# A change to a kernel

A Trainium2 kernel in raw Bass for eight cores. Each change is traced through the code before it is run; then its result is given, and at the end why.

## The inputs

From the reference program:

~~~python
kernel_name = 'mk_seq_postln_d1_jaxref_1024_fb30e6'
def setup_inputs(seed: int = 0):
    np.random.seed(seed)
    _w = jnp.asarray
    def _L0_attn_setup():
        import jax, jax.numpy as jnp
        import numpy as np
        D_MODEL = 1024
        D_STATE = 16
        D_CONV = 4
        EXPAND = 2
        D_INNER = D_MODEL * EXPAND
        B, L = (2, 1024)
        key = jax.random.key(seed)
        ks = jax.random.split(key, 8)
        x = jax.random.normal(ks[0], (B, L, D_MODEL), dtype=jnp.float32)
        W_in = jax.random.normal(ks[1], (2 * D_INNER, D_MODEL), dtype=jnp.float32) / np.sqrt(D_MODEL)
        conv_w = jax.random.normal(ks[2], (D_INNER, 1, D_CONV), dtype=jnp.float32) / np.sqrt(D_CONV)
        conv_b = jnp.zeros((D_INNER,), dtype=jnp.float32)
        W_x = jax.random.normal(ks[3], (2 * D_STATE + 1, D_INNER), dtype=jnp.float32) / np.sqrt(D_INNER)
        w_dt = jax.random.normal(ks[4], (D_INNER,), dtype=jnp.float32) * 0.01
        dt_init = jnp.exp(jax.random.uniform(ks[5], (D_INNER,)) * (np.log(0.1) - np.log(0.001)) + np.log(0.001))
        b_dt = jnp.log(jnp.expm1(dt_init))
        A_log = jnp.log(jnp.broadcast_to(jnp.arange(1, D_STATE + 1, dtype=jnp.float32), (D_INNER, D_STATE)))
        D_param = jnp.ones((D_INNER,), dtype=jnp.float32)
        W_out = jax.random.normal(ks[6], (D_MODEL, D_INNER), dtype=jnp.float32) / np.sqrt(D_INNER)
        return {'x': x, 'W_in': W_in, 'conv_w': conv_w, 'conv_b': conv_b, 'W_x': W_x, 'w_dt': w_dt, 'b_dt': b_dt, 'A_log': A_log, 'D_param': D_param, 'W_out': W_out}
    _L0_attn_in = _L0_attn_setup()
    def _L0_ffn_setup():
        import jax, jax.numpy as jnp
        import numpy as np
        LORA_DIM = 16
        LORA_TOKEN_INDEX = 1
        B, S, D, H = (4, 2048, 1024, 4096)
        key = jax.random.key(seed)
        ks = jax.random.split(key, 6)
        x = jax.random.normal(ks[0], (B, S, D), dtype=jnp.float32)
        W1 = jax.random.normal(ks[1], (H, D), dtype=jnp.float32) * 0.02
        b1 = jnp.zeros((H,), dtype=jnp.float32)
        W2 = jax.random.normal(ks[2], (D, H), dtype=jnp.float32) * 0.02
        b2 = jnp.zeros((D,), dtype=jnp.float32)
        scale = jnp.asarray(0.001, dtype=jnp.float32)
        return {'x': x, 'W1': W1, 'b1': b1, 'W2': W2, 'b2': b2, 'scale': scale}
    _L0_ffn_in = _L0_ffn_setup()
    _d = {
        "L0_attn_x": _L0_attn_in["x"],
        "L0_attn_W_in": _L0_attn_in["W_in"],
        "L0_attn_conv_w": _L0_attn_in["conv_w"],
        "L0_attn_conv_b": _L0_attn_in["conv_b"],
        "L0_attn_W_x": _L0_attn_in["W_x"],
        "L0_attn_w_dt": _L0_attn_in["w_dt"],
        "L0_attn_b_dt": _L0_attn_in["b_dt"],
        "L0_attn_A_log": _L0_attn_in["A_log"],
        "L0_attn_D_param": _L0_attn_in["D_param"],
        "L0_attn_W_out": _L0_attn_in["W_out"],
        "L0_ffn_W1": _L0_ffn_in["W1"],
        "L0_ffn_b1": _L0_ffn_in["b1"],
        "L0_ffn_W2": _L0_ffn_in["W2"],
        "L0_ffn_b2": _L0_ffn_in["b2"],
        "L0_ffn_scale": _L0_ffn_in["scale"],
    }
    _x0 = _d["L0_attn_x"]
    _d["L0_attn_x"] = jax.random.normal(jax.random.fold_in(jax.random.key(seed), 1), (16, 2048, 1024), dtype=_x0.dtype)
    del _x0
    return _d
~~~

## The kernel

This version passes the check below. Parts that the changes do not touch are left out, as marked.

~~~python
import collections
import numpy as np
import concourse.bass as bass
import concourse.mybir as mybir
from concourse.bass_utils import run_bass_kernel_spmd
F32 = mybir.dt.float32
FP16 = mybir.dt.float16
BF16 = mybir.dt.bfloat16
AF = mybir.ActivationFunctionType
OP = mybir.AluOpType
P = 128
B_LOC = 2
L = 2048
DM = 1024
DIN = 2048
NST = 16
H = 4096
T = 512
TH = 256
NC = B_LOC * L // T
CPS = L // T
NDT = DIN // P
NKD = DM // P
NP = 8
G = NC * NDT
CS = NDT * NP
# ... lines 27 to 38 stand in the diff
def x_slots(c, j):
# ... lines 40 to 84 stand in the diff
    pool = collections.defaultdict(list)
    for c in range(NC):
        for j in range(NDT):
            s1, s2 = x_slots(c, j)
            pe[s1].append(("X1", c, j))
            pe[s2].append(("X2", c, j))
            pool[s1].append(("CD", c, j))
            act[s1 + 1].append(("X1", c, j))
            pool[s1 + 1].append(("HALO", c, j))
            act[s2 + 1].append(("X2", c, j))
        b14 = (c - 1) * CS + 14 * NP
# ... lines 96 to 100 left out
        pe[b14 + 6].append(("PR3", c))
        act[b14 + 7].append(("PR3", c))
        for k in range(NP):
            pool[b14 + NP + k + 1].append(("DP", c, k))
# ... lines 105 to 112 stand in the diff
        act[(g - 1) * NP + 6].append(("VT", g))
        pool[g * NP + 2].append(("DD", g))
        if (g // NDT) % CPS < CPS - 1:
            for q in range(4):
                pool[g * NP + 2 * q + 2].insert(0, ("STATE", g, q))
# ... lines 118 to 127 stand in the diff
                pool[s + 2].append(("RB",) + it[:4])
            elif it[0] == "F2" and it[4] == 3:
                act[s + 1].append(it)
                pool[s + 2].append(("RB",) + it[:4])
            elif it[0] == "F1" and it[3] % 2 == 1:
                act[s + 1].append(it)
            elif it[0] == "ST":
# ... lines 135 to 140 left out
                if it[3] == 1 and it[2] == 0 and it[1] % CPS == 0:
# ... lines 142 to 144 left out
            elif it[0] == "UT":
                act[s + 1].append(it)
                pool[s + 1].append(("SU",) + it[1:])
            elif it[0] == "T2" and it[3] == 1:
                act[s + 1].append(it)
            elif it[0] in ("LRA", "LRB"):
                act[s + 1].append(it)
                if it[0] == "LRB":
                    pool[s + 2].append(("E2", it[1]))
    return pe, act, pool
def place_casts(pe, pool):
    order = [(s, tile) for s in sorted(pe) for it in pe[s] for tile, _ in tiles_of(it)]
    n_direct = next(i for i, (s, tile) in enumerate(order) if s >= CS)
    first = -CS - 1
# ... lines 159 to 183 left out
        for it in act[s]:
# ... lines 185 to 193 left out
        for it in pe[s]:
# ... lines 195 to 222 left out
def stream(pe, of):
    order, gone, at, n = [], [], {}, 0
    for s in sorted(pe):
        for it in pe[s]:
# ... lines 227 to 236 left out
def build_nc():
# ... lines 238 to 240 left out
    prm_in = nc.dram_tensor("prm", [P, N_PRM], F32, kind="ExternalInput").ap()
# ... lines 242 to 244 left out
    xt_scr = nc.dram_tensor("xt_scr", [NC, P, NKD * T], BF16, kind="Internal").ap()
    w_scr = nc.dram_tensor("w_scr", [N_TILES, P, 1024], BF16, kind="Internal").ap()
    c_scr = nc.dram_tensor("c_scr", [2, NST, T], BF16, kind="Internal").ap()
    pe_at, act_at, pool_at = plan()
    n_direct = place_casts(pe_at, pool_at)
    bank_of = banks(pe_at, act_at)
    w_order, w_gone, w_at = stream(pe_at, bank_of)
# ... lines 252 to 258 left out
    s_cast = {}
    for s in pool_at:
        for it in pool_at[s]:
            if it[0] in ("CAST", "XCAST"):
                s_cast[it[:2]] = nc.alloc_semaphore(f"s_{it[0].lower()}{it[1]}")
    s_wld = [nc.alloc_semaphore(f"s_wld{j}") for j in range(NW)]
    s_wfirst = [nc.alloc_semaphore(f"s_wfirst{j}") for j in range(NW)]
    s_xfirst = [nc.alloc_semaphore(f"s_xfirst{j}") for j in range(2)]
    s_wused = nc.alloc_semaphore("s_wused")
    s_xld = [nc.alloc_semaphore(f"s_xld{j}") for j in range(2)]
    s_full = [nc.alloc_semaphore(f"s_full{j}") for j in range(3)]
    s_empty = [nc.alloc_semaphore(f"s_empty{j}") for j in range(3)]
    s_dbx = nc.alloc_semaphore("s_dbx")
    s_yq = nc.alloc_semaphore("s_yq")
# ... lines 273 to 276 left out
    s_edt = nc.alloc_semaphore("s_edt")
    s_delta = nc.alloc_semaphore("s_delta")
    s_da = nc.alloc_semaphore("s_da")
    s_resid = nc.alloc_semaphore("s_resid")
    s_lnv = nc.alloc_semaphore("s_lnv")
    s_rstd = nc.alloc_semaphore("s_rstd")
# ... lines 283 to 285 left out
    s_v = nc.alloc_semaphore("s_v")
# ... lines 287 to 290 left out
    s_m2 = nc.alloc_semaphore("s_m2")
    s_var = nc.alloc_semaphore("s_var")
    s_sub = nc.alloc_semaphore("s_sub")
    s_norm = nc.alloc_semaphore("s_norm")
    s_lt = nc.alloc_semaphore("s_lt")
    s_su = nc.alloc_semaphore("s_su")
    s_e2 = nc.alloc_semaphore("s_e2")
    s_out = [nc.alloc_semaphore(f"s_out{h}") for h in range(2)]
# ... lines 299 to 308 stand in the diff
        return (b * (CPS - 1) + kc) * NDT * 4 + dt * 4 + q + 1
    cst = nc.alloc_sbuf_tensor("cst_sb", [P, N_CST], BF16)
    prm = nc.alloc_sbuf_tensor("prm_sb", [P, N_PRM], F32)
    xT = [nc.alloc_sbuf_tensor(f"xT{j}", [P, NKD * T], BF16) for j in range(2)]
    xpre = [nc.alloc_sbuf_tensor(f"xpre{j}", [P, 4 + T], BF16) for j in range(2)]
# ... lines 314 to 320 stand in the diff
    bt = nc.alloc_sbuf_tensor("bt", [P, 4 * 2 * NST], BF16)
    dp = nc.alloc_sbuf_tensor("dp", [P, NP * 1024], BF16)
    crep = nc.alloc_sbuf_tensor("crep", [P, NST * T], BF16)
    delta = [nc.alloc_sbuf_tensor(f"delta{j}", [P, T], F32) for j in range(2)]
    vv = nc.alloc_sbuf_tensor("vv", [P, T], BF16)
    vt = [nc.alloc_sbuf_tensor(f"vt{j}", [P, T], BF16) for j in range(2)]
    da = nc.alloc_sbuf_tensor("da", [P, NDA * T], FP16)
# ... lines 328 to 341 stand in the diff
    lt2 = nc.alloc_sbuf_tensor("lt2", [P, 32 * 16], BF16)
    ltrow = nc.alloc_sbuf_tensor("ltrow", [16, DM], BF16)
# ... lines 344 to 350 stand in the diff
    ps_y = nc.alloc_psum_tensor("ps_y", [P, T], F32)
    ps_f = [nc.alloc_psum_tensor(f"ps_f{j}", [P, 512], F32) for j in range(3)]
    ident = cst[:, K_ID:K_ID + P]
# ... lines 354 to 363 stand in the diff
        sy.dma_start(out=prm[:], in_=prm_in).then_inc(s_prm, 16)
        cast_seen = set()
# ... lines 366 to 383 stand in the diff
                    sy.wait_ge(s_full[j], n)
                else:
                    sy.wait_ge(s_wused, n)
            to = wr[:, (i % NW) * 1024:(i % NW + 1) * 1024]
            if isinstance(tile, tuple):
                _, c, h, u = tile
                if c < 2 and h == 0 and u == 0:
                    sy.wait_ge(s_cast[("XCAST", c)], 16)
                src = xt_scr[c].rearrange("p (k t) -> p k t", k=NKD)
                sy.dma_start(out=to[:, 0:512].rearrange("p (k t) -> p k t", k=2),
                             in_=src[:, 2 * u:2 * u + 2, h * TH:(h + 1) * TH]).then_inc(s_wld[i % NW], 16)
            else:
                group = tile - tile % 4 if tile < T_DT else T_DT
                if group not in cast_seen:
                    cast_seen.add(group)
                    sy.wait_ge(s_cast[("CAST", group)], 16)
                sy.dma_start(out=to, in_=w_scr[tile]).then_inc(s_wld[i % NW], 16)
        for h in range(2):
            sy.wait_ge(s_out[h], 16 * NC)
    def tensor_program(t):
        def weights(it, k):
            i = w_at[it] + k
            if i < n_direct:
                t.wait_ge(s_wfirst[i % NW], 16 * (i // NW + 1))
            else:
                before = len(range(i % NW, n_direct, NW))
                t.wait_ge(s_wld[i % NW], 16 * (i // NW + 1 - before))
            return wr[:, (i % NW) * 1024:(i % NW + 1) * 1024]
        def bank(key):
            j, n = bank_of[key]
# ... lines 414 to 416 left out
        def full(key):
            return s_full[bank_of[key][0]]
        def products(s):
            g, k = divmod(s, NP)
            c, dt = divmod(g, NDT)
# ... lines 422 to 431 left out
                             start=True, stop=True)
            i.then_inc(s_dbx, 1)
        def sum_states(g, q):
            if q == 0:
# ... lines 436 to 442 stand in the diff
                at = ((qi % NHM) * 4 + n) * T
                i = t.matmul(ps_y[:], ident, hm[:, at:at + T], start=False, stop=(q == 3 and n == 3))
            i.then_inc(s_yq, 1)
        def in_proj(it, c):
# ... lines 447 to 453 stand in the diff
                i = t.matmul(ps[:], w[:, k * P:(k + 1) * P], xT[c % 2][:, k * T:(k + 1) * T],
                             start=(k == 0), stop=(k == NKD - 1))
            i.then_inc(full(it), 1)
# ... lines 457 to 466 left out
        def dt_rows(it):
            _, c = it
            ps = bank(it)
            t.wait_ge(*emptied(("X2", c, NDT - 1)))
# ... lines 471 to 477 stand in the diff
            i.then_inc(full(it), 1)
        def bc_rows(it):
            _, c = it
# ... lines 481 to 487 stand in the diff
            ps = bank(it)
            t.wait_ge(*emptied(("PR2", c)))
            for tb in range(4):
# ... lines 491 to 493 left out
        def v_cols(it):
            _, g = it
            ps = bank(it)
            t.wait_ge(s_v, g + 1)
            for tb in range(4):
                i = t.matmul(ps[:, tb * P:(tb + 1) * P], vv[:, tb * P:(tb + 1) * P], ident,
                             start=True, stop=True)
            i.then_inc(full(it), 1)
        def out_proj(it):
            _, c, h, u, k = it
            ps = bank(it[:4]) if k == 0 else ps_f[bank_of[it[:4]][0]]
            if u == 0 and k == 0 and h == 0:
                t.wait_ge(s_y, c * NDT + NDT - 1)
            for e in range(2):
                w = weights(it, e)
                for kt in range(8):
# ... lines 510 to 516 stand in the diff
                w = weights(it, 2)
                t.matmul(ps[:], ident, w[:, 0:512], start=False, stop=True).then_inc(full(it[:4]), 1)
        def stats(it):
            _, c, h, k = it
            ps = bank(it)
            t.wait_ge(s_rb, n_resid("OUT" if k == 1 else "F2", c, h, 3))
            t.wait_ge(*emptied(("OUT" if k == 1 else "F2", c, h, 3)))
            for e, src in enumerate((y1, sq)):
                for q in range(NKD):
                    i = t.matmul(ps[:, e * TH:(e + 1) * TH], ones, half(src, h, q),
                                 start=(e == 0 and q == 0), stop=(e == 1 and q == NKD - 1))
            i.then_inc(full(it), 1)
        def lora_u(it):
            _, c, h = it
            ps = bank(it)
            t.wait_ge(s_norm, n_st(c, h, 1) * 2)
            if h == 0 and c % CPS == 0:
                t.wait_ge(s_lt, c // CPS + 1)
            for k in range(NKD):
                i = t.matmul(ps[0:16, 0:TH], ltS[:, k * 16:(k + 1) * 16], half(y1, h, k),
                             start=(k == 0), stop=(k == NKD - 1))
            i.then_inc(full(it), 1)
        def lora_rows(it):
            _, b = it
            t.wait_ge(s_lt, b + 1)
            for e, key in enumerate((it, ("LRA2", b))):
                ps = bank(key)
# ... lines 544 to 547 left out
                i.then_inc(full(key), 1)
# ... lines 549 to 556 left out
        def up_proj(it):
            _, c, h, u = it
            ps = bank(it)
            if u == 0:
                t.wait_ge(s_norm, n_st(c, h, 1) * 2)
            for e in range(2):
                w = weights(it, e)
                for k in range(NKD):
# ... lines 565 to 567 left out
            if u % 2 == 1:
                if u == 1:
                    t.wait_ge(s_su, 2 * c + h + 1)
                    if h == 0 and c % CPS == 0:
                        t.wait_ge(*emptied(("LRA2", c // CPS)))
                for v in (u - 1, u):
                    key = ("F1", c, h, v)
                    for e in range(2):
                        m = 2 * v + e
                        i = t.matmul(ps_f[bank_of[key][0]][:, e * TH:(e + 1) * TH],
# ... lines 578 to 580 left out
                    i.then_inc(full(key), 1)
        def lora_t(it):
            _, c, h, k = it
# ... lines 584 to 590 stand in the diff
        def down_proj(it):
            _, c, h, u, k = it
            ps = bank(it[:4]) if k == 0 else ps_f[bank_of[it[:4]][0]]
            if u == 0:
                t.wait_ge(*emptied(("F1", c, h, 4 * k + 3)))
            for e in range(2):
# ... lines 597 to 603 stand in the diff
                if u == 0:
                    t.wait_ge(*emptied(("T2", c, h)))
                    if h == 0 and c % CPS == 0:
                        t.wait_ge(s_e2, c // CPS + 1)
# ... lines 608 to 616 left out
        for s in range(S0, S1):
            if 0 <= s < G * NP:
                products(s)
            g, k = divmod(s, NP)
# ... lines 621 to 624 left out
            for it in pe_at.get(s, ()):
                kind = it[0]
                if kind == "X1":
                    in_proj(it, it[1])
                elif kind == "Z":
# ... lines 630 to 644 left out
                elif kind == "UT":
                    lora_u(it)
                elif kind == "LRA":
                    lora_rows(it)
                elif kind == "LRB":
                    lora_cols(it)
                elif kind == "F1":
                    up_proj(it)
                elif kind == "T2":
                    lora_t(it)
                elif kind == "F2":
                    down_proj(it)
    def scalar_program(s_):
        def bank(key):
            j, n = bank_of[key]
            s_.wait_ge(s_full[j], n + 1)
            return ps_f[j]
        def free(key):
            return s_empty[bank_of[key][0]]
        def xpre_copy(it):
# ... lines 665 to 667 left out
                s_.wait_ge(s_halo, n - 1)
            s_.copy(xpre[n % 2][:, 4:4 + T], ps[:]).then_inc(free(it), 1)
        def xc_silu(it):
# ... lines 671 to 679 stand in the diff
            ps = bank(it)
            if g >= NZ:
                s_.wait_ge(s_y, g - NZ + 1)
            s_.activation(zs[:, (g % NZ) * T:(g % NZ + 1) * T], ps[:], AF.Silu).then_inc(free(it), 1)
        def rows_copy(it):
            s_.copy(dtrep[:], bank(it)[:]).then_inc(free(it), 1)
        def bc_copy(it):
# ... lines 687 to 690 left out
            s_.copy(bc[:], ps[0:32, :]).then_inc(free(it), 1)
# ... lines 692 to 697 left out
        def bt_copy(it):
# ... lines 699 to 702 left out
            s_.copy(bt[:], ps[:, 0:4 * 2 * NST]).then_inc(free(it), 1)
        def delta_exp(g):
            c, dt = divmod(g, NDT)
# ... lines 706 to 709 left out
            s_.activation(delta[g % 2][:], dtrep[:], AF.Exp, bias=prm[:, C_BDT + dt:C_BDT + dt + 1],
                          scale=prm[:, C_WDT + dt:C_WDT + dt + 1]).then_inc(s_edt, 1)
        def delta_ln(g):
            s_.wait_ge(s_edt, g + 1)
            s_.activation(delta[g % 2][:], delta[g % 2][:], AF.Ln, bias=1.0).then_inc(s_delta, 1)
        def decays(s):
# ... lines 716 to 719 left out
            for n in range(2):
                e = 2 * s + n
                if e >= NDA:
                    s_.wait_ge(s_scan, e - NDA + 1)
                s_.activation(da[:, (e % NDA) * T:(e % NDA + 1) * T], delta[g % 2][:], AF.Exp,
                              scale=a_col(dt, 2 * k + n)).then_inc(s_da, 1)
        def vt_copy(it):
            _, g = it
            s_.copy(vt[g % 2][:], bank(it)[:]).then_inc(free(it), 1)
        def resid_copy(it):
            kind, c, h, u = it[:4]
            ps = bank(it[:4])
            if kind == "OUT" and u == 0 and c > 0:
                s_.wait_ge(s_out[h], 16 * c)
            at = slice(2 * u * TH, (2 * u + 2) * TH)
            s_.copy(rr[h][:, at], ps[:]).then_inc(s_resid, 1)
            s_.activation(sq[h][:, at], ps[:], AF.Square).then_inc(free(it[:4]), 1)
        def stats_copy(it):
# ... lines 738 to 741 left out
                s_.wait_ge(s_sub, 2 * (n - 1))
            s_.copy(stt[:], ps[:]).then_inc(free(it), 1)
        def rstd_of(it):
# ... lines 745 to 759 stand in the diff
            _, b = it
            s_.copy(ltrow[:, 0:512], bank(it)[0:16, :]).then_inc(free(it), 1)
            s_.copy(ltrow[:, 512:1024], bank(("LRA2", b))[0:16, :]).then_inc(free(("LRA2", b)), 1)
# ... lines 763 to 778 stand in the diff
            _, c, h, _k = it
            ps = bank(it[:3])
            s_.activation(su2[0:16, :], ps[0:16, 0:TH], AF.Copy,
                          scale=prm[0:16, C_SCL:C_SCL + 1]).then_inc(free(it[:3]), 1)
        def store(it):
            _, c, h = it
            s_.wait_ge(s_norm, 2 * n_st(c, h, 2))
            b, kc = divmod(c, CPS)
            at = kc * T + h * TH
            s_.dma_start(out=out_hbm[b].rearrange("(q p) t -> p q t", p=P)[:, :, at:at + TH],
                         in_=rr[h][:].rearrange("p (q t) -> p q t", q=NKD)).then_inc(s_out[h], 16)
        s_.wait_ge(s_prm, 16)
        s_.activation(prm[:, 0:256], prm[:, 0:256], AF.Exp).then_inc(s_expa, 1)
        s_.wait_ge(s_setup, N_SETUP)
        for s in range(S0, S1):
            its = act_at.get(s, ())
            for it in its:
                kind = it[0]
                if kind == "X1":
# ... lines 798 to 840 left out
    def vector_program(v):
        def scan(s, n):
# ... lines 843 to 845 left out
            st = 2 * (k % 2) + n
            if n == 0:
                v.wait_ge(s_dbx, s + 1)
                if k % 2 == 0 and qi >= 2:
                    gp, qp = divmod(qi - 2, 4)
                    if (gp // NDT) % CPS < CPS - 1:
# ... lines 852 to 855 left out
            first = 0.0
            if c % CPS > 0:
                if n == 0 and k % 2 == 0:
                    v.wait_ge(s_state, n_state(g - NDT, k // 2))
                at = dt * NST + 2 * k + n
                first = state[:, at:at + 1]
            at = ((qi % 2) * 4 + st) * T
            v.tensor_tensor_scan(hq[:, at:at + T], da[:, (e % NDA) * T:(e % NDA + 1) * T],
                                 ps_dbx[s % 2][:, n:2 * T:2], first, OP.mult, OP.add).then_inc(s_scan, 1)
        def times_c(qi):
            g, q = divmod(qi, 4)
# ... lines 867 to 869 left out
            if qi >= NHM:
                v.wait_ge(s_yq, qi - NHM + 1)
            v.tensor_tensor(hm[:, (qi % NHM) * 4 * T:(qi % NHM + 1) * 4 * T],
# ... lines 873 to 884 stand in the diff
            if s < G * NP:
                scan(s, 0)
            if s >= 2 and s % 2 == 0 and s <= G * NP:
# ... lines 888 to 892 left out
    def gpsimd_program(p):
        def setup():
            p.wait_ge(s_expa, 1)
            p.tensor_scalar(prm[:, 0:256], prm[:, 0:256], -1.0, None, OP.mult).then_inc(s_setup, 1)
            p.tensor_scalar(msk1[:], prm[0:16, C_M1:C_M1 + 4], prm[0:16, C_SCL:C_SCL + 1], None,
                            OP.mult).then_inc(s_setup, 1)
            p.memset(ltS[:], 0.0).then_inc(s_setup, 1)
            p.memset(lt2[:], 0.0).then_inc(s_setup, 1)
            p.memset(su2[:], 1.0).then_inc(s_setup, 1)
            p.wait_ge(s_setup, N_SETUP)
        def x_cast(it):
            p.dma_start(out=xt_scr[it[1]], in_=xt_in[it[1]]).then_inc(s_cast[it], 16)
        def x_first(it):
            _, c = it
            p.dma_start(out=xT[c][:], in_=xt_in[c]).then_inc(s_xfirst[c], 16)
        def w_first(it):
            _, i = it
            if i >= NW:
                j, n = w_gone[i - NW]
                if j < 3:
                    p.wait_ge(s_full[j], n)
                else:
                    p.wait_ge(s_wused, n)
            p.dma_start(out=wr[:, (i % NW) * 1024:(i % NW + 1) * 1024],
                        in_=wts_in[w_order[i]]).then_inc(s_wfirst[i % NW], 16)
        def w_cast(it):
            _, i, n = it
            p.dma_start(out=w_scr[i:i + n].rearrange("a p e -> (a p) e"),
                        in_=wts_in[i:i + n].rearrange("a p e -> (a p) e")).then_inc(s_cast[it[:2]], 16)
        def halo_cols(it):
            _, c, j = it
            n = c * NDT + j
            p.wait_ge(*emptied(("X1", c, j)))
            if c % CPS < CPS - 1:
                p.tensor_copy(halo[c % 2][:, j * 4:j * 4 + 3], xpre[n % 2][:, T + 1:T + 4])
            if c % CPS == 0:
# ... lines 929 to 932 left out
        def conv_diag(it):
            _, c, j = it
            n = c * NDT + j
            if n >= 2:
                p.wait_ge(*emptied(("X2",) + divmod(n - 2, NDT)))
            w = prm[:, C_CWD + j * 5:C_CWD + j * 5 + 4]
            p.tensor_tensor(cdiag[n % 2][:].rearrange("p (k e) -> p k e", k=4),
                            ident.unsqueeze(1).broadcast_to([P, 4, P]),
                            w.unsqueeze(2).broadcast_to([P, 4, P]), OP.mult).then_inc(s_cd, 1)
        def d_diag(it):
            _, g = it
            j = g % NDT
            if g >= 2:
                p.wait_ge(s_yq, 4 * (g - 2) + 1)
            p.tensor_scalar(ddiag[g % 2][:], ident, prm[:, C_CWD + j * 5 + 4:C_CWD + j * 5 + 5], None,
                            OP.mult).then_inc(s_dd, 1)
        def v_tile(it):
            _, g = it
            p.wait_ge(s_delta, g + 1)
# ... lines 952 to 958 stand in the diff
            if c > 0:
                p.wait_ge(s_dbx, (c * NDT - 1) * NP + k + 1)
            b = bt[:].rearrange("p (a n) -> p a n", a=4)[:, :, 2 * k:2 * k + 2]
            p.tensor_tensor(dp[:, k * 1024:(k + 1) * 1024].rearrange("p (a t n) -> p a t n", a=4, n=2),
                            ident.unsqueeze(1).unsqueeze(3).broadcast_to([P, 4, P, 2]),
                            b.unsqueeze(2).broadcast_to([P, 4, P, 2]), OP.mult).then_inc(s_dp, 1)
        def c_spread(it):
# ... lines 966 to 969 left out
            p.dma_start(out=crep[:, q * 4 * T:(q + 1) * 4 * T].rearrange("p (n t) -> p n t", n=4),
                        in_=c_scr[c % 2][4 * q:4 * q + 4].unsqueeze(0).broadcast_to([P, 4, T])
                        ).then_inc(s_crep[q], 16)
        def keep_state(it):
            _, g, q = it
            qi = 4 * g + q
            at = (g % NDT) * NST + 4 * q
            p.tensor_copy(state[:, at:at + 4],
                          hq[:, (qi % 2) * 4 * T:(qi % 2 + 1) * 4 * T]
                          .rearrange("p (n t) -> p n t", n=4)[:, :, T - 1]).then_inc(s_state, 1)
        def resid_cast(it):
            _, kind, c, h, u = it
            p.wait_ge(s_resid, n_resid(kind, c, h, u))
            at = slice(2 * u * TH, (2 * u + 2) * TH)
            p.tensor_copy(y1[h][:, at], rr[h][:, at]).then_inc(s_rb, 1)
        def variance(it):
            _, c, h, k = it
# ... lines 987 to 996 stand in the diff
            _, c, h, k, e = it
            p.wait_ge(s_rb, n_resid("OUT" if k == 1 else "F2", c, h, 3))
            p.tensor_tensor(quarter(rr[h], e), quarter(rr[h], e),
                            stt[:, 0:TH].unsqueeze(1).broadcast_to([P, 4, TH]),
                            OP.subtract).then_inc(s_sub, 1)
        def times_rstd(it):
            _, c, h, k, e = it
            n = n_st(c, h, k)
            p.wait_ge(s_rstd, n)
            p.wait_ge(s_sub, 2 * n)
            p.tensor_tensor(quarter(y1[h] if k == 1 else rr[h], e), quarter(rr[h], e),
                            rstd[:].unsqueeze(1).broadcast_to([P, 4, TH]), OP.mult).then_inc(s_norm, 1)
        def lora_tokens(it):
            _, c = it
            p.wait_ge(s_norm, 2 * n_st(c, 0, 1))
            y = y1[0][:].rearrange("p (k t) -> p k t", k=NKD)
            p.tensor_copy(ltT[:].rearrange("p (k t) -> p k t", k=NKD), y[:, :, 1:17])
            p.tensor_copy(ltS[:].rearrange("p (k t) -> p k t", k=NKD)[:, :, 0:8:2], y[:, :, 2:10:2])
            for q in range(4):
                i = p.tensor_copy(lt2[:].rearrange("p (k t) -> p k t", k=32)[:, q * 8:(q + 1) * 8,
# ... lines 1017 to 1019 left out
        def lora_scale(it):
            _, c, h = it
            p.wait_ge(*emptied(("UT", c, h)))
            p.tensor_tensor(su[:].rearrange("p (k t) -> p k t", k=4),
                            ut[:].unsqueeze(1).broadcast_to([16, 4, TH]),
                            msk1[:].unsqueeze(2).broadcast_to([16, 4, TH]), OP.mult).then_inc(s_su, 1)
        def lora_even(it):
            _, b = it
# ... lines 1028 to 1034 stand in the diff
        for s in range(S0, S1):
            if s == S0 + 1:
                setup()
                p.wait_ge(s_cst, 16)
            if s % 2 == 0 and 2 <= s <= G * NP:
                p.wait_ge(s_hm, s // 2)
            for it in pool_at.get(s, ()):
# ... lines 1042 to 1085 left out
def kernel(L0_attn_x, L0_attn_W_in, L0_attn_conv_w, L0_attn_conv_b, L0_attn_W_x,
# ... lines 1087 to 1102 left out
    prm = np.zeros((P, N_PRM), dtype=np.float32)
# ... lines 1104 to 1134 left out
~~~

## The check

Each version is built for the chip and then run in the instruction-level simulator with its race detector on. The run must end, and the outputs must be finite and agree with the reference within bounds. A version can fail by a data race, a semaphore race, a deadlock, NaN or inf, wrong values, a read of memory that it has not written, or a refusal by the build. The simulator fills memory that was never written with NaN and refuses most reads of bytes that still belong to an earlier tile.

## Change 1, to the kernel above

~~~diff
--- before.py
+++ after.py
@@ -27,12 +27,12 @@
 EPS = 1e-5
 N_SETUP = 5
 T_X, T_Z, T_WO, T_W1, T_W2, T_DT, N_TILES = 0, 16, 32, 48, 80, 112, 114
-NW = 8
-NXC = 20
-NY = 20
+NW = 7
+NR = 40
 NZ = 3
-NDA = 11
-NHM = 3
+NDA = 9
+NHM = 2
+NH = 52
 C_ALOG, C_WDT, C_BDT, C_CB, C_CWD, C_B1, C_SCL, C_EPS, C_M1, C_M2, N_PRM = \
     0, 256, 272, 288, 304, 384, 416, 417, 418, 422, 426
 K_ID, K_ONE, K_SEL, K_WX, N_CST = 0, 128, 256, 320, 832
@@ -40,45 +40,70 @@
     base = (c - 1) * CS
     if c == 0:
         return base + 6 * j, base + 6 * j + 7
-    if c == 1:
-        dt = [1, 1, 2, 3, 4, 4, 5, 6, 7, 7, 8, 9, 10, 10, 11, 12][j]
-        first = base + dt * NP
-        return (first + 3, first + 6) if j in (1, 5, 9, 13) else (first, first + 2)
-    if j < 4:
-        first = base + (j // 2) * NP
-        return (first, first + 2) if j % 2 == 0 else (first + 3, first + 6)
-    first = base + (j - 2) * NP
-    return first, first + 2
+    dt = [1, 2, 3, 4, 5, 6, 7, 8, 9, 10, 11, 11, 12, 12, 13, 13][j]
+    first = base + dt * NP
+    return (first + 4, first + 7) if j in (11, 13, 15) else (first, first + 3)
+def post_items(c):
+    out = [[[("OUT", c, h, u, k) for k in range(2)] for u in range(4)] for h in range(2)]
+    up = [[[("F1", c, h, u), ("F1", c, h, u + 1)] for u in range(0, 16, 2)] for h in range(2)]
+    def down(cc, h):
+        return [[("F2", cc, h, u, k) if cc >= 0 else ("GAP",) for k in range(4)] for u in range(4)]
+    def t2(cc, h):
+        return [("T2", cc, h, k) if cc >= 0 else ("GAP",) for k in range(2)]
+    def st(cc, h, k):
+        return [("ST", cc, h, k) if cc >= 0 else ("GAP",)]
+    def lora(kind):
+        return [(kind, c // CPS)] if c % CPS == 0 else []
+    o0, o1 = out
+    u0, u1 = up
+    d0, d1 = down(c, 0), down(c, 1)
+    if c == NC - 1:
+        its = o0[0] + o0[1] + o0[2] + o0[3] + o1[0]
+        its += st(c, 0, 1) + o1[1] + o1[2] + o1[3] + [("UT", c, 0)] + u0[0] + u0[1] + st(c, 1, 1)
+        its += sum(u0[2:], []) + t2(c, 0) + d0[0][:2] + [("UT", c, 1)] + d0[0][2:] + sum(d0[1:], [])
+        its += u1[0] + st(c, 0, 2) + sum(u1[1:], []) + t2(c, 1) + sum(d1, [])
+        return its + [("GAP",)] * 3 + st(c, 1, 2)
+    old = down(c - 1, 1)
+    its = t2(c - 1, 1) + old[0] + o0[0] + o0[1] + o0[2] + o0[3]
+    its += old[1][:2] + st(c, 0, 1) + old[1][2:] + old[2] + lora("LRA") + [("UT", c, 0)]
+    its += u0[0] + old[3] + lora("LRB") + u0[1] + st(c - 1, 1, 2) + u0[2] + u0[3] + u0[4] + u0[5] + o1[0]
+    its += u0[6] + o1[1] + u0[7] + o1[2] + o1[3]
+    its += t2(c, 0) + d0[0][:2] + st(c, 1, 1) + d0[0][2:] + d0[1] + [("UT", c, 1)]
+    its += u1[0] + d0[2] + u1[1] + u1[2] + u1[3] + d0[3] + u1[4] + u1[5] + u1[6] + st(c, 0, 2) + u1[7]
+    if c == NC - 2:
+        its += t2(c, 1) + sum(d1, []) + [("GAP",)] * 2 + st(c, 1, 2)
+    return its
 def post_slots(c):
     base = (c + 1) * CS
     if c == NC - 1:
         return [base + 6 + k for k in range(120)]
-    at = [base + p for p in (5, 6, 7)] + [base + NP + p for p in (1, 3, 4, 5, 7)]
-    for dt in range(2, 14):
-        at += [base + dt * NP + p for p in (1, 3, 4, 5, 6, 7)]
-    at += [base + 14 * NP + p for p in (0, 1, 2, 5, 6, 7)]
-    at += [base + 15 * NP + p for p in range(8)]
+    if c == NC - 2:
+        return [base + k for k in range(-1, CS + 6) if k % NP != 3]
+    at = []
+    for dt in range(NDT):
+        use = (1, 2, 4, 5, 6, 7)
+        if dt == 0:
+            use = (0, 1, 2, 4, 5, 6, 7)
+        elif dt in (11, 12, 13):
+            use = (1, 2, 5, 6, 7)
+        elif dt == 14:
+            use = (0, 1, 2, 5, 6, 7)
+        elif dt == 15:
+            use = (0, 1, 2, 4, 5, 6, 7)
+        at += [base + dt * NP + p for p in use]
     return at
-def post_items(c):
-    its = []
-    out0 = [("OUT", c, 0, u, k) for u in range(4) for k in range(2)]
-    out1 = [("OUT", c, 1, u, k) for u in range(4) for k in range(2)]
-    f1 = [[("F1", c, h, u) for u in range(16)] for h in range(2)]
-    its += out0[:3]
-    if c > 0:
-        its += [("ST", c - 1, 1, 2)]
-    its += out0[3:] + out1[:2] + [("ST", c, 0, 1)] + out1[2:]
-    if c % CPS == 0:
-        its += [("LRA", c // CPS), ("LRB", c // CPS)]
-    for h in range(2):
-        its += [("UT", c, h)] + f1[h][:4]
-        its += [("ST", c, 1, 1)] if h == 0 else [("ST", c, 0, 2)]
-        its += f1[h][4:]
-        its += [("T2", c, h, 0), ("T2", c, h, 1)]
-        its += [("F2", c, h, u, k) for u in range(4) for k in range(4)]
-    if c == NC - 1:
-        its += [("GAP",)] * 3 + [("ST", c, 1, 2)]
-    return its
+def place(at, its):
+    placed, n = [], 0
+    for it in its:
+        if it[0] == "F1" and it[3] % 2 == 0:
+            while not (at[n] % NP in (1, 4, 6) and at[n + 1] == at[n] + 1):
+                n += 1
+        if it[0] != "GAP":
+            placed.append((at[n], it))
+        assert it[0] != "OUT" or at[n] >= (it[1] + 1) * CS + 5, (at[n], it)
+        if it[0] not in ("ST", "UT"):
+            n += 1
+    return placed
 def plan():
     pe = collections.defaultdict(list)
     act = collections.defaultdict(list)
@@ -105,8 +130,8 @@
         for q in range(4):
             pool[b14 + NP + 2 * q + 3].append(("CREP", c, q))
     for g in range(G):
-        pe[(g - 1) * NP + 2].append(("Z", g))
-        act[(g - 1) * NP + 3].append(("Z", g))
+        pe[(g - 1) * NP + 3].append(("Z", g))
+        act[(g - 1) * NP + 4].append(("Z", g))
         act[(g - 1) * NP + 1].append(("DEL", g))
         pool[(g - 1) * NP + 3].insert(0, ("V", g))
         pe[(g - 1) * NP + 5].append(("VT", g))
@@ -118,10 +143,7 @@
     for c in range(NC):
         at = post_slots(c)
         its = post_items(c)
-        assert len(its) <= len(at), (len(its), len(at))
-        for s, it in zip(at, its):
-            if it[0] == "GAP":
-                continue
+        for s, it in place(at, its):
             pe[s].append(it)
             if it[0] == "OUT" and it[4] == 1:
                 act[s + 1].append(it)
@@ -299,10 +321,14 @@
     def emptied(key):
         j, n = bank_of[key]
         return s_empty[j], n + 1
+    resid_order = [it[:4] for s in sorted(act_at) for it in act_at[s] if it[0] in ("OUT", "F2")]
+    resid_count = {key: n + 1 for n, key in enumerate(resid_order)}
+    st_count = {it[1:]: n + 1 for n, it in enumerate(it for s in sorted(pe_at) for it in pe_at[s]
+                                                     if it[0] == "ST")}
     def n_resid(kind, c, h, u):
-        return c * 16 + (0 if kind == "OUT" else 8) + h * 4 + u + 1
+        return resid_count[(kind, c, h, u)]
     def n_st(c, h, k):
-        return c * 4 + (k - 1) * 2 + h + 1
+        return st_count[(c, h, k)]
     def n_state(g, q):
         c, dt = divmod(g, NDT)
         b, kc = divmod(c, CPS)
@@ -314,7 +340,7 @@
     halo = [nc.alloc_sbuf_tensor(f"halo{j}", [P, NDT * 4], BF16) for j in range(2)]
     cdiag = [nc.alloc_sbuf_tensor(f"cdiag{j}", [P, 4 * P], BF16) for j in range(2)]
     ddiag = [nc.alloc_sbuf_tensor(f"ddiag{j}", [P, P], BF16) for j in range(2)]
-    xc = nc.alloc_sbuf_tensor("xc", [P, NXC * T], BF16)
+    xy = nc.alloc_sbuf_tensor("xy", [P, NR * T], BF16)
     zs = nc.alloc_sbuf_tensor("zs", [P, NZ * T], BF16)
     dtrep = nc.alloc_sbuf_tensor("dtrep", [P, T], F32)
     bc = nc.alloc_sbuf_tensor("bc", [2 * NST, T], BF16)
@@ -328,14 +354,12 @@
     hq = nc.alloc_sbuf_tensor("hq", [P, 2 * 4 * T], BF16)
     hm = nc.alloc_sbuf_tensor("hm", [P, NHM * 4 * T], BF16)
     state = nc.alloc_sbuf_tensor("state", [P, NDT * NST], F32)
-    yy = nc.alloc_sbuf_tensor("yy", [P, NY * T], BF16)
     wr = nc.alloc_sbuf_tensor("wr", [P, NW * 1024], BF16)
     rr = [nc.alloc_sbuf_tensor(f"rr{h}", [P, NKD * TH], F32) for h in range(2)]
     sq = [nc.alloc_sbuf_tensor(f"sq{h}", [P, NKD * TH], BF16) for h in range(2)]
     y1 = [nc.alloc_sbuf_tensor(f"y1{h}", [P, NKD * TH], BF16) for h in range(2)]
-    hh = nc.alloc_sbuf_tensor("hh", [P, 32 * TH], BF16)
+    hh = nc.alloc_sbuf_tensor("hh", [P, NH * TH], BF16)
     stt = nc.alloc_sbuf_tensor("stt", [P, 2 * TH], F32)
-    var = nc.alloc_sbuf_tensor("var", [P, TH], F32)
     rstd = nc.alloc_sbuf_tensor("rstd", [P, TH], F32)
     ltT = nc.alloc_sbuf_tensor("ltT", [P, NKD * 16], BF16)
     ltS = nc.alloc_sbuf_tensor("ltS", [P, NKD * 16], BF16)
@@ -344,7 +368,6 @@
     msk1 = nc.alloc_sbuf_tensor("msk1", [16, 4], F32)
     ut = nc.alloc_sbuf_tensor("ut", [16, TH], F32)
     su = nc.alloc_sbuf_tensor("su", [16, 4 * TH], BF16)
-    e2v = nc.alloc_sbuf_tensor("e2v", [16, TH], F32)
     e2z = nc.alloc_sbuf_tensor("e2z", [17, DM], BF16)
     su2 = nc.alloc_sbuf_tensor("su2", [32, TH], BF16)
     ps_dbx = [nc.alloc_psum_tensor(f"ps_dbx{j}", [P, 2 * T], F32) for j in range(2)]
@@ -354,10 +377,11 @@
     ones = cst[:, K_ONE:K_ONE + P]
     def a_col(dt, n):
         return prm[:, C_ALOG + dt * NST + n:C_ALOG + dt * NST + n + 1]
-    def xc_tile(i):
-        return xc[:, (i % NXC) * T:(i % NXC + 1) * T]
-    def y_tile(g):
-        return yy[:, (g % NY) * T:(g % NY + 1) * T]
+    def xy_tile(g):
+        return xy[:, (g % NR) * T:(g % NR + 1) * T]
+    def h_tile(c, h, m):
+        at = ((2 * c + h) * 32 + m) % NH
+        return hh[:, at * TH:(at + 1) * TH]
     def half(t, h, q):
         return t[h][:, q * TH:(q + 1) * TH]
     def sync_program(sy):
@@ -366,18 +390,21 @@
         x_after = {}
         for c in range(NC):
             if c >= 2:
-                x_after.setdefault(w_at[("Z", (c - 1) * NDT - 1)] + NW, []).append(c)
-        def x_load(c):
-            sy.wait_ge(s_cast[("XCAST", c)], 16)
-            if c >= 2:
-                j, k = bank_of[("Z", (c - 1) * NDT - 1)]
-                sy.wait_ge(s_full[j], k + 1)
-            sy.dma_start(out=xT[c % 2][:], in_=xt_scr[c]).then_inc(s_xld[c % 2], 16)
+                for k in range(NKD):
+                    at = min(w_at[("Z", (c - 1) * NDT - 1)] + NW + k, w_at[("X1", c, 0)])
+                    x_after.setdefault(at, []).append((c, k))
+        def x_load(c, k):
+            if k == 0:
+                sy.wait_ge(s_cast[("XCAST", c)], 16)
+                j, n = bank_of[("Z", (c - 1) * NDT - 1)]
+                sy.wait_ge(s_full[j], n + 1)
+            sy.dma_start(out=xT[c % 2][:, k * T:(k + 1) * T],
+                         in_=xt_scr[c][:, k * T:(k + 1) * T]).then_inc(s_xld[c % 2], 16)
         for i, tile in enumerate(w_order):
             if i < n_direct:
                 continue
-            for c in x_after.get(i, ()):
-                x_load(c)
+            for c, k in x_after.get(i, ()):
+                x_load(c, k)
             if i >= NW:
                 j, n = w_gone[i - NW]
                 if j < 3:
@@ -436,7 +463,7 @@
                 if g > 0:
                     t.wait_ge(s_y, g)
                 t.wait_ge(s_dd, g + 1)
-                t.matmul(ps_y[:], ddiag[g % 2][:], xc_tile(g), start=True, stop=False)
+                t.matmul(ps_y[:], ddiag[g % 2][:], xy_tile(g), start=True, stop=False)
             qi = 4 * g + q
             t.wait_ge(s_hm, qi + 1)
             for n in range(4):
@@ -447,7 +474,7 @@
             if c < 2:
                 t.wait_ge(s_xfirst[c], 16)
             else:
-                t.wait_ge(s_xld[c % 2], 16 * (c // 2))
+                t.wait_ge(s_xld[c % 2], 16 * NKD * (c // 2))
             w = weights(it, 0)
             ps = bank(it)
             for k in range(NKD):
@@ -471,7 +498,7 @@
             for e in range(2):
                 w = weights(it, e)
                 for k in range(8):
-                    i = t.matmul(ps[:], w[:, k * P:(k + 1) * P], xc_tile(c * NDT + e * 8 + k),
+                    i = t.matmul(ps[:], w[:, k * P:(k + 1) * P], xy_tile(c * NDT + e * 8 + k),
                                  start=(e == 0 and k == 0), stop=(e == 1 and k == 7))
                 if e == 0:
                     i.then_inc(s_wused, 1)
@@ -481,7 +508,7 @@
             ps = bank(it)
             for k in range(NDT):
                 i = t.matmul(ps[0:32, :], cst[:, K_WX + k * 32:K_WX + (k + 1) * 32],
-                             xc_tile(c * NDT + k), start=(k == 0), stop=(k == NDT - 1))
+                             xy_tile(c * NDT + k), start=(k == 0), stop=(k == NDT - 1))
             i.then_inc(full(it), 1)
         def bc_cols(it):
             _, c = it
@@ -510,7 +537,7 @@
                     if u == 0 and k == 0 and h == 0 and e == 1 and kt == 7:
                         t.wait_ge(s_y, (c + 1) * NDT)
                     i = t.matmul(ps[:, k * TH:(k + 1) * TH], w[:, kt * P:(kt + 1) * P],
-                                 y_tile(c * NDT + e * 8 + kt)[:, h * TH:(h + 1) * TH],
+                                 xy_tile(c * NDT + e * 8 + kt)[:, h * TH:(h + 1) * TH],
                                  start=(k == 0 and e == 0 and kt == 0), stop=False)
                 i.then_inc(s_wused, 1)
             if k == 1:
@@ -584,7 +611,7 @@
             ps = bank(it[:3]) if k == 0 else ps_f[bank_of[it[:3]][0]]
             t.wait_ge(*emptied(("F1", c, h, 13 + 2 * k)))
             for kt in (range(28), range(28, 32))[k]:
-                i = t.matmul(ps[0:16, 0:TH], lt2[:, kt * 16:(kt + 1) * 16], hh[:, kt * TH:(kt + 1) * TH],
+                i = t.matmul(ps[0:16, 0:TH], lt2[:, kt * 16:(kt + 1) * 16], h_tile(c, h, kt),
                              start=(kt == 0), stop=(kt == 31))
             if k == 1:
                 i.then_inc(full(it[:3]), 1)
@@ -597,7 +624,7 @@
                 w = weights(it, e)
                 for kt in range(8):
                     i = t.matmul(ps[:, e * TH:(e + 1) * TH], w[:, kt * P:(kt + 1) * P],
-                                 hh[:, (k * 8 + kt) * TH:(k * 8 + kt + 1) * TH],
+                                 h_tile(c, h, k * 8 + kt),
                                  start=(k == 0 and e == 0 and kt == 0), stop=False)
                 i.then_inc(s_wused, 1)
             if k == 3:
@@ -671,9 +698,9 @@
             _, c, j = it
             n = c * NDT + j
             ps = bank(it)
-            if n >= NXC:
-                s_.wait_ge(s_yq, 4 * (n - NXC) + 1)
-            s_.activation(xc_tile(n), ps[:], AF.Silu,
+            if n >= NR:
+                s_.wait_ge(s_resid, n_resid("OUT", (n - NR) // NDT, 1, 3))
+            s_.activation(xy_tile(n), ps[:], AF.Silu,
                           bias=prm[:, C_CB + j:C_CB + j + 1]).then_inc(free(it), 1)
         def z_silu(it):
             _, g = it
@@ -745,15 +772,15 @@
             _, c, h, k = it
             n = n_st(c, h, k)
             s_.wait_ge(s_var, n)
-            s_.activation(var[:], var[:], AF.Ln, bias=prm[:, C_EPS:C_EPS + 1]).then_inc(s_lnv, 1)
-            if n > 1:
-                s_.wait_ge(s_norm, 2 * (n - 1))
+            s_.activation(rstd[:], rstd[:], AF.Ln, bias=prm[:, C_EPS:C_EPS + 1]).then_inc(s_lnv, 1)
             s_.wait_ge(s_lnv, n)
-            s_.activation(rstd[:], var[:], AF.Exp, scale=-0.5).then_inc(s_rstd, 1)
+            s_.activation(rstd[:], rstd[:], AF.Exp, scale=-0.5).then_inc(s_rstd, 1)
         def ut_copy(it):
             _, c, h = it
             ps = bank(it)
-            if 2 * c + h > 0:
+            if h == 1 and c % CPS == 0:
+                s_.wait_ge(s_e2, c // CPS + 1)
+            elif 2 * c + h > 0:
                 s_.wait_ge(s_su, 2 * c + h)
             s_.copy(ut[:], ps[0:16, 0:TH]).then_inc(free(it), 1)
         def ltrow_copy(it):
@@ -763,16 +790,15 @@
         def e2_copy(it):
             _, b = it
             ps = bank(it)
-            if b > 0:
-                s_.wait_ge(s_e2, b)
-            s_.copy(e2v[:], ps[0:16, 0:TH]).then_inc(free(it), 1)
+            s_.wait_ge(s_su, 2 * CPS * b + 1)
+            s_.copy(ut[:], ps[0:16, 0:TH]).then_inc(free(it), 1)
         def gelu(it):
             _, c, h, u = it
             for v in (u - 1, u):
                 ps = bank(("F1", c, h, v))
                 for e in range(2):
                     m = 2 * v + e
-                    i = s_.activation(hh[:, m * TH:(m + 1) * TH], ps[:, e * TH:(e + 1) * TH], AF.Gelu,
+                    i = s_.activation(h_tile(c, h, m), ps[:, e * TH:(e + 1) * TH], AF.Gelu,
                                       bias=prm[:, C_B1 + m:C_B1 + m + 1])
                 i.then_inc(free(("F1", c, h, v)), 1)
         def t2_copy(it):
@@ -873,12 +899,9 @@
                             hq[:, (qi % 2) * 4 * T:(qi % 2 + 1) * 4 * T],
                             crep[:, q * 4 * T:(q + 1) * 4 * T], OP.mult).then_inc(s_hm, 1)
         def gate(g):
-            c, dt = divmod(g, NDT)
             v.wait_ge(s_yq, 4 * g + 4)
             v.wait_ge(*emptied(("Z", g)))
-            if dt == NY - NDT and c > 0:
-                v.wait_ge(s_resid, n_resid("OUT", c - 1, 1, 3))
-            v.tensor_tensor(y_tile(g), ps_y[:], zs[:, (g % NZ) * T:(g % NZ + 1) * T],
+            v.tensor_tensor(xy_tile(g), ps_y[:], zs[:, (g % NZ) * T:(g % NZ + 1) * T],
                             OP.mult).then_inc(s_y, 1)
         for s in range(0, G * NP + 5):
             g, k = divmod(s, NP)
@@ -952,7 +975,7 @@
             p.wait_ge(*emptied(("X2",) + divmod(g, NDT)))
             if g > 0:
                 p.wait_ge(*emptied(("VT", g - 1)))
-            p.tensor_tensor(vv[:], delta[g % 2][:], xc_tile(g), OP.mult).then_inc(s_v, 1)
+            p.tensor_tensor(vv[:], delta[g % 2][:], xy_tile(g), OP.mult).then_inc(s_v, 1)
         def b_diag(it):
             _, c, k = it
             p.wait_ge(*emptied(("PR3", c)))
@@ -987,10 +1010,10 @@
             n = n_st(c, h, k)
             p.wait_ge(*emptied(("ST", c, h, k)))
             if n > 1:
-                p.wait_ge(s_rstd, n - 1)
-            p.tensor_tensor(var[:], stt[:, 0:TH], stt[:, 0:TH], OP.mult).then_inc(s_m2, 1)
+                p.wait_ge(s_norm, 2 * (n - 1))
+            p.tensor_tensor(rstd[:], stt[:, 0:TH], stt[:, 0:TH], OP.mult).then_inc(s_m2, 1)
             p.wait_ge(s_m2, n)
-            p.tensor_tensor(var[:], stt[:, TH:2 * TH], var[:], OP.subtract).then_inc(s_var, 1)
+            p.tensor_tensor(rstd[:], stt[:, TH:2 * TH], rstd[:], OP.subtract).then_inc(s_var, 1)
         def quarter(t, k):
             return t[:, k * 4 * TH:(k + 1) * 4 * TH].rearrange("p (q t) -> p q t", q=4)
         def minus_mean(it):
@@ -1028,7 +1051,7 @@
             p.wait_ge(*emptied(("LRB", b)))
             m = prm[0:16, C_M2:C_M2 + 4]
             p.tensor_tensor(e2z[0:16, :].rearrange("p (k t) -> p k t", k=4),
-                            e2v[:].unsqueeze(1).broadcast_to([16, 4, TH]),
+                            ut[:].unsqueeze(1).broadcast_to([16, 4, TH]),
                             m.unsqueeze(2).broadcast_to([16, 4, TH]), OP.mult).then_inc(s_e2, 1)
         p.dma_start(out=cst[:], in_=cst_in).then_inc(s_cst, 16)
         p.dma_start(out=e2z[16:17, :], in_=b2_in).then_inc(s_b2, 16)
~~~

### Trace

1. Hunks in order.
- Constants: `NW` 8→7, `NXC`/`NY` 20+20 → `NR = 40`, `NDA` 11→9, `NHM` 3→2, `NH = 52`.
- `x_slots`: one table for every c ≥ 1.
- `post_items`, `post_slots`, `place`: new order, in which T2/F2 of (c-1,1) run inside chunk c.
- `Z` moves one slot later.
- `n_resid`, `n_st` become counts taken from the order.
- `xc` and `yy` merge into `xy`; `hh` grows; `var` and `e2v` go.
- `x_load` is split into 8 DMAs, and `s_xld` waits 16·NKD.
- `xc_silu` waits on `s_resid`; LN works in `rstd`; `ut` is shared with E2; `gate` loses a wait.

2. Space. `xy` is 40·1024 B, equal to 20+20 before. `hh` gains 20·512 = 10240. Given back: `wr` 2048, `da` 2048, `hm` 4096, `var` 1024, `e2v` 1024, together 10240. The net is 0, so the kernel still fits.

3. Does `gate(g)` overwrite `xy_tile(g)` while it is read? It waits `s_yq` 4g+4. The `ddiag` matmul is earlier on PE, whose matmuls complete in order (the Trainium skill, TensorE page). The PR and DT reads of the chunk are earlier still. Pool's `v_tile` read feeds `vv`, VT, `vt`, products, scan, hm and then `s_yq`, so that chain orders it as well.

4. Slot reuse at n = 40 (c=2, j=8). The silu waits for `n_resid("OUT", 0, 1, 3)`. That count is raised by ACT itself, so its place matters. Walk `place` for c=0, base 128:
- GAPs take idx 0–5 and o0 takes 6–13 (idx 6 is position 7, so the assert holds).
- ST stands at 16, LRA at 22, u0[0] at 23–24, LRB at 29, u0[1] at 31–32, a GAP at 33.
- u0[2..5] take 35–42, o1[0] 43–44, u0[6] 45–46, o1[1] 47–48, u0[7] 49–50, o1[2] 51–52, o1[3] 53–54.
- Idx 54 is dt 8, position 7, slot 199, so its ACT copy is in slot 200.
- X2(2,8) is at PE slot 128+72+3 = 203 and ACT slot 204.

The copy comes first. n = 56 needs chunk 1, whose order without LRA/LRB is earlier. Tiles n-40 of 0..15 belong to chunk 0, so the index is right. The wait is met, with four slots to spare.

5. Does chunk 0 fit in its 95 slots? t2 55–56, d0[0] 57–60, d0[1] 61–64, u1[0] 65–66, d0[2] 67–70, u1[1] 72–73, u1[2] 75–76, u1[3] 77–78, d0[3] 79–82, u1[4] 83–84, u1[5] 86–87, u1[6] 89–90, u1[7] 91–92. It fits. Chunk 6 has 118 slots and ends with ST at idx 112, slot 1023. Chunk 5's last F1 is at dt 15 position 2, before chunk 6's first slot at base-1. Chunk 7 starts at 1030.

6. `hh` with 52 tiles has no explicit wait on reuse; only PE order guards it. For h=1, m ≥ 20 lands on (c,0) tile m-20, last read by d0[3]. u1[5] (m = 20..23) comes after d0[3] in both order variants. For m < 20 it lands on (c-1,1) tile m+12, read by old[3], which is earlier. For h=0, m ≥ 20 lands on (c-1,1) tile m-20; u0[5] follows old[3]. m < 20 lands on (c-1,0), finished long before. Gelu waits on the F1 bank being full, which implies that earlier PE reads are complete.

7. LoRA buffers with F2(3,1) now inside chunk 4. `lt2` is rewritten after the norm of ST(4,0,1), idx 16, and T2(3,1) is at idx 0–1. `e2z` is rewritten after LRB, and LRB follows old[3]. `su` for (c,1) is written after UT(c,1), behind all of u0. `su2`: T2(c,0) follows old[3], and T2(c,1) follows d0. All are ordered through PE.

8. `ut` sharing, b=1: `ut_copy(4,0)` waits `s_su` 8, `e2_copy` waits `s_su` 9, which is SU(4,0), and `ut_copy(4,1)` waits `s_e2` 2. ACT meets UT (idx 23), then LRB, then UT(·,1), so the cycle closes. `lora_even` waits for `emptied(LRB)` before it reads.

9. `rstd` in place: `variance(n)` waits `s_norm` 2(n-1), so the readers are done, and they in turn waited for `s_rstd`. Ln waits `s_var` and Exp waits `s_lnv`. ST entries stand at least 10 slots apart, the closest being chunk 7 at about 1040 and 1051.

10. `y1`, `sq`, `rr`: OUT(c,1,0) rewrites them after ST(c-1,1,2), which PE meets before u0[2]. For c=1 ST is at slot 41 of the chunk and the OUT copy at 54; the store of that half is queued by ACT in between, if its offset is no more than 12 (the offset is left out). The old gap was about 11. For h=0 the gap is 14 or more.

11. `x_load`: for c=2, Z(15) is at slot 115. X1(2,0), at slot 136, caps the index, which is at or above `n_direct` because its slot is ≥ 128. The waits are 128 at c=2 and 256 at c=4, matching 8·16 per load. Only full totals are awaited. Part 0 waits for Z full, and the later parts follow it on the same issuing queue.

12. Could PE wait for a norm that Pool places too late? Pool at an even slot s waits `s_hm` s/2, which needs products(s). So a PE wait at slot t must be met by Pool work in slots of at most about t. Gaps from ST to UT: 8 slots for c=1 (21→29) and c=5 (73→81), 7 for c=6 (17→24, 65→72). ST to LRA is 8 for c=0; before it was 9. The Pool offsets are in lines left out. The gaps look chosen for them, but this is not closed here.

13. F1 pairs hold two of the three banks. VT at position 5, or X2 at 7, comes ahead in its slot and takes the third. UT or ST in the first slot of a pair is emptied by ACT one slot later. `banks` is left out; nothing printed forms a cycle. `NHM=2`, `NDA=9` and `NW=7` are followed by generic waits.

14. Weighing: no race or wrong index was found. The riskiest new access is the silu into `xy_tile(n)` over an old gated tile, closed by `s_.wait_ge(s_resid, n_resid("OUT", (n - NR) // NDT, 1, 3))`. The remaining risk is a deadlock from the tighter ST-to-UT gaps or the bank plan. The forecast is a pass.

Verdict before the run: it passes the check (chance of passing: 76 in 100).

### Result

The version passed the check. It also gave the right result on a Trainium2 chip.

## Why change 1 passed

A near version deadlocked:

~~~text
DeadlockException: Deadlock detected!
simulate(): machine quiescent with 5 timeline(s) still parked — deadlock:
  Core 0: PE waits for SP, SP waits for PE.
  Core 0: PE is stuck at I-5353 (EventSemaphore, just before kernel.py:480): s_xld0 (Sem159) is 96 and must be >= 128. SP I-82 (DMACopy, kernel.py:400) would add 16, but comes 2 instructions after I-80, where SP is stuck; 17 more instructions would add to it.
  Core 0: SP is stuck at I-80 (EventSemaphore, just before kernel.py:426): s_full1 (Sem162) is 37 and must be >= 38. PE I-5363 (Matmult, kernel.py:480) would add 1, but comes 10 instructions after I-5353, where PE is stuck; 279 more instructions would add to it.
[cut]
~~~

From that version to this one (the hunks that bear on the fault; 5 others are left out):

~~~diff
--- before.py
+++ after.py
@@ -392,5 +392,6 @@
             if c >= 2:
                 for k in range(NKD):
-                    x_after.setdefault(w_at[("Z", (c - 1) * NDT - 1)] + NW + k, []).append((c, k))
+                    at = min(w_at[("Z", (c - 1) * NDT - 1)] + NW + k, w_at[("X1", c, 0)])
+                    x_after.setdefault(at, []).append((c, k))
         def x_load(c, k):
             if k == 0:
~~~

The easiest place to break is the point in SP's weight stream where the eight x parts are issued. The near version put part `k` before weight `w_at[("Z", (c - 1) * NDT - 1)] + NW + k`.

For c=2, `Z` 15 is at slot 115. Then come `Z` 16 (123), `Z` 17 (131), two `OUT` tiles (135) and `X1` (136). If the left-out two DT tiles precede `Z` 15, as the message's six issued parts imply, `X1` has index Z+5.

Weight Z+12 reuses `X1`'s slot, since `NW` is 7, so SP waits for `X1` to finish. Only parts 0 to 5 precede that wait: `s_xld0` is 96 and `X1` needs 128. The missing increment of `s_full1` comes from I-5363, ten instructions after I-5353. That fits two further waits and `X1`'s own eight matmuls. I-82, part 6, stands behind I-80.

The line that prevents this is `at = min(w_at[("Z", (c - 1) * NDT - 1)] + NW + k, w_at[("X1", c, 0)])`. Every part is issued before `X1`'s own weight. Each weight wait ahead of it concerns a tile used before `X1`, and part 0 itself waits for the chunk's `XCAST` DMA and the earlier `Z`, neither of which needs `X1`. The code and the message decide this case.

The trace in hindsight. The forecast was right. Step 11 came nearest: it saw that `X1(2,0)` "caps the index" and that the waits are 128 and 256. It did not test whether a weight wait ahead of a late part depends on `X1` itself, which is the real risk.

Step 10 is false in "The old gap was about 11": by the measure used for the new gap, the old `ST` is at slot 9 of the chunk and the `OUT` copy at 21, which is 12.

Steps 10, 12 and 13 rested on left-out lines: the store offset, the Pool offsets and `banks`. The pass settles those doubts for this schedule. The counts in steps 2, 4, 5, 6 and 8 hold on recount.

To carry over. When a load is split into parts spread over an in-order stream that also waits for ring slots, find the first consumer of the whole load. Then check that no slot wait ahead of the last part needs that consumer to have run.
